# A change to a kernel

A Trainium2 kernel in Tile for eight cores. Each change is traced through the code before it is run; then its result is given, and at the end why.

## The inputs

From the reference program:

~~~python
kernel_name = 'mk_recurrent_d1_jaxref_r4_f62941'
~~~

The reference program's inputs, by name, type and shape, before any split over the cores:

~~~text
L0_attn_x: bfloat16 [2, 2048, 512]
L0_attn_conv_w: bfloat16 [512, 1, 4]
L0_attn_conv_b: bfloat16 [512]
L0_attn_xproj_w: bfloat16 [160, 512]
L0_attn_dtproj_w: bfloat16 [512, 128]
L0_attn_dtproj_b: bfloat16 [512]
L0_attn_A_log: bfloat16 [512, 16]
L0_attn_D_param: bfloat16 [512]
L0_ffn_wg: bfloat16 [512, 8]
L0_ffn_fc1_w: bfloat16 [8, 512, 2048]
L0_ffn_fc1_b: bfloat16 [8, 2048]
L0_ffn_fc2_w: bfloat16 [8, 2048, 512]
L0_ffn_fc2_b: bfloat16 [8, 512]
~~~

## The kernel

This version passes the check below. Parts that the changes do not touch are left out, as marked.

~~~python
from contextlib import ExitStack
import numpy as np
import concourse.bass as bass
import concourse.tile as tile
from concourse import mybir
from concourse.libnrt import (
    PhysicalAddress,
    get_dma_mask_from_physical,
    logical_to_physical_core_id,
)
F32 = mybir.dt.float32
BF16 = mybir.dt.bfloat16
I32 = mybir.dt.int32
U32 = mybir.dt.uint32
AF = mybir.ActivationFunctionType
OP = mybir.AluOpType
AX = mybir.AxisListType
POOL = mybir.EngineType.Pool
NR = 8
S = 4096
D = 512
NS = 16
E = 8
CAP = 1024
HID = 2048
TOK = 512
T = 2048
EPS = 1e-5
TCH = 1024
NCH = T // TCH
N_ARMS = 256
# ... lines 32 to 44 left out
def _bits(mask):
    return [e for e in range(16) if mask >> e & 1]
def _spread(src, dsts):
    routes = {d: get_dma_mask_from_physical(src, d) for d in dsts}
    per = 16 // len(dsts)
# ... lines 50 to 60 left out
class Arm:
    def __init__(self, arm):
        self.me = arm.logical % NR
        base = arm.logical - self.me
        self.phys = [
            logical_to_physical_core_id(base + r, arm.node_id_4 & 1, trn_type="TRN2")
            for r in range(NR)
        ]
    def spread(self, ranks):
        m = _spread(self.phys[self.me], [self.phys[r] for r in ranks])
        return {r: m[self.phys[r]] for r in ranks}
    def xfer(self, src, dst, rank, mask, sem):
        pa = PhysicalAddress.from_phys(self.phys[rank])
        return bass.RemoteDMATransfer(
            dma_engine_mask=mask,
            srcs=[src],
            dsts=[bass.Dst(dst, rid=pa.rid, pnc=pa.pnc, write_sem=sem.sem)],
            alu_op=bass.HOSTGEN_ALU_COPY,
        )
def kernel(tc, ins, outs):
    nc = tc.nc
    x = ins["L0_attn_x"]
    out = outs[0]
    xf = x[:, :, :].rearrange("b t d -> (b t) d")
    of = out[:, :, :].rearrange("b t d -> (b t) d")
    bcd = nc.dram_tensor("bcd", [32, T], BF16)
    eod = nc.dram_tensor("eod", [E * CAP, D], BF16)
    fin_d = [nc.dram_tensor(f"fin_d{j}", [NR, 128 * D], BF16) for j in range(4)]
    cnp = np.zeros((128, 385), np.float32)
    cnp[:, 0:128] = np.eye(128)
    cnp[:, 128:256] = np.tril(np.ones((128, 128)), -1)
    cnp[:, 256:384] = np.arange(128)[None, :]
    cnp[:, 384] = np.arange(128)
    c_all = nc.inline_tensor(cnp, name="c_all")
    pid_s = nc.sync.partition_id()
    pid_v = nc.vector.partition_id()
    with ExitStack() as es:
        cst = es.enter_context(tc.tile_pool(name="cst", bufs=1))
        wk = es.enter_context(tc.tile_pool(name="wk", bufs=2))
        ps = es.enter_context(tc.tile_pool(name="ps", bufs=2, space=bass.MemoryType.PSUM))
        info_all = cst.tile([128, 8, 16], F32, name="info_all")
        u2 = cst.tile([128, 4, TOK], BF16, name="u2")
        xna = cst.tile([128, 4, TOK], BF16, name="xna")
        dta = cst.tile([128, T], BF16, name="dta")
        yx = cst.tile([128, 4, 4, 128], BF16, name="yx")
        cc = es.enter_context(
            tc.collective(
                replica_groups=[list(range(8))],
                shared_outs=[info_all[:], u2[:], xna[:], dta[:], yx[:], bcd[:, :], eod[:, :]] + [f[:, :] for f in fin_d],
                sems=11,
            )
        )
        s_info, s_dt, s_u, s_eo, s_y, s_bc, s_x = cc.sems[:7]
        s_fin = cc.sems[7:]
        es.enter_context(tc.manual_schedule())
        nc.scalar.preload_act_table_set("natural_log_exp_and_others")
        ones512 = cst.tile([128, 512], BF16, name="ones512")
        nc.vector.memset(ones512[:], 1.0)
        ones = ones512[:, 0:128]
        def keep_warm(n):
            pw = ps.tile([128, 512], F32, name="pw", tag="y", bufs=1)
            for _ in range(n):
                nc.tensor.matmul(pw[:], ones, ones512[:], start=True, stop=True)
        keep_warm(7)
        xt = cst.tile([128, 4, D], BF16, name="xt")
        for j in range(4):
            nc.sync.dma_start(out=xt[:, j, :], in_=xf[bass.ds(pid_s * TOK + j * 128, 128), :])
        call = cst.tile([128, 385], F32, name="call")
        nc.scalar.dma_start(out=call[:], in_=c_all[:, :])
        rampf = call[:, 256:384]
        wgt = cst.tile([128, 4, E], BF16, name="wgt")
        nc.scalar.dma_start(out=wgt[:], in_=ins["L0_ffn_wg"][:, :].rearrange("(k p) e -> p k e", p=128))
        cw = cst.tile([128, 16], BF16, name="cw")
# ... lines 134 to 137 left out
        xh = cst.tile([3, D], BF16, name="xh")
        nc.sync.dma_start(out=xh[:], in_=xf[bass.ds((pid_s * TOK + (S - 3)) % S, 3), :])
        xpw = cst.tile([128, 2, D], BF16, name="xpw", tag="c1")
        nc.scalar.dma_start(out=xpw[:, 0, :], in_=ins["L0_attn_xproj_w"][0:128, :])
        nc.scalar.dma_start(out=xpw[0:32, 1, :], in_=ins["L0_attn_xproj_w"][128:160, :])
        small = cst.tile([128, 6], BF16, name="small")
        nc.sync.dma_start(out=small[:, 0:4], in_=ins["L0_attn_conv_b"][:].rearrange("(k p) -> p k", p=128))
        dtw = cst.tile([128, 128], BF16, name="dtw")
        nc.sync.dma_start(out=dtw[:], in_=ins["L0_attn_dtproj_w"][:, :])
        b1r = cst.tile([16, 128], BF16, name="b1r")
        nc.sync.dma_start(out=b1r[:], in_=ins["L0_ffn_fc1_b"][0, :].rearrange("(m p) -> m p", p=128))
        nc.sync.dma_start(out=small[:, 4:5], in_=ins["L0_attn_dtproj_b"][:].rearrange("(k p) -> p k", p=128))
        alog = cst.tile([128, NS], BF16, name="alog")
        nc.sync.dma_start(out=alog[:], in_=ins["L0_attn_A_log"][:, :])
        b2r = cst.tile([1, D], BF16, name="b2r")
        nc.sync.dma_start(out=b2r[:], in_=ins["L0_ffn_fc2_b"][:, :])
        nc.sync.dma_start(out=small[:, 5:6], in_=ins["L0_attn_D_param"][:].rearrange("(k p) -> p k", p=128))
        w1 = cst.tile([128, 4, HID], BF16, name="w1")
        w2 = cst.tile([128, 16, D], BF16, name="w2")
        bigA = cst.tile([128, 4, 2048], BF16, name="bigA", tag="h1")
        seg = cst.tile([128, 8, 64], BF16, name="seg")
        nc.gpsimd.memset(seg[:], 1.0)
        nc.gpsimd.memset(seg[:, :, 0:1], 0.0)
        epst = cst.tile([128, 1], F32, name="epst")
        nc.vector.memset(epst[:], EPS)
        ident = cst.tile([128, 128], BF16, name="ident")
        nc.vector.tensor_copy(ident[:], call[:, 0:128])
        tri = cst.tile([128, 128], BF16, name="tri")
        nc.vector.tensor_copy(tri[:], call[:, 128:256])
        pidf = cst.tile([128, 1], F32, name="pidf")
        nc.vector.tensor_copy(pidf[:], call[:, bass.ds(pid_v + 256, 1)])
        hmask = cst.tile([128, 1], F32, name="hmask")
# ... lines 170 to 172 left out
        cwf = cst.tile([128, 16], F32, name="cwf")
# ... lines 174 to 177 left out
        NCOL = 32
        ohlo = cst.tile([128, 128, NCOL], BF16, name="ohlo", tag="g1")
        nc.gpsimd.tensor_copy(ohlo[:], rampf.unsqueeze(2).to_broadcast([128, 128, NCOL]))
        xT = bigA[:, 0, :].rearrange("p (k t) -> p k t", k=4)
        mv = cst.tile([128, 5, 2], F32, name="mv")
        for j in range(4):
            st = wk.tile([128, 6], F32, name="st", tag="st")
            nc.vector.bn_stats(st[:], xt[:, j, :])
            nc.vector.bn_aggr(mv[:, j, :], st[:])
            pt = ps.tile([128, 4, 128], BF16, name="pt", tag="tp")
# ... lines 188 to 190 left out
        st = wk.tile([128, 6], F32, name="st", tag="st")
# ... lines 192 to 194 left out
        lv = cst.tile([128, 5], F32, name="lv")
        rst = cst.tile([128, 5], F32, name="rst")
        nmt = cst.tile([128, 5], F32, name="nmt")
# ... lines 198 to 200 left out
        pr = ps.tile([128, 512], F32, name="pr", tag="fo", bufs=1)
# ... lines 202 to 208 left out
        xpT = cst.tile([128, 4, 160], BF16, name="xpT")
        pts = []
        for h in range(2):
            pt = ps.tile([128, 2, 160], BF16, name="pt", tag="fc", bufs=3)
# ... lines 213 to 217 left out
        ptw = ps.tile([128, 144], BF16, name="ptw", tag="fc", bufs=3)
# ... lines 219 to 221 left out
        dtwT = cst.tile([128, 128], BF16, name="dtwT")
        b1 = cst.tile([128, 16], F32, name="b1")
        xn = bigA[:, 1, :].rearrange("p (k t) -> p k t", k=4)
        def normalize(eng, j):
            if eng is nc.scalar:
                eng.activation(xn[:, j, :], xt[:, j, :], AF.Identity, bias=nmt[:, j : j + 1], scale=rst[:, j : j + 1])
            else:
                eng.tensor_scalar(xn[:, j, :], xt[:, j, :], rst[:, j : j + 1], nmt[:, j : j + 1], OP.mult, OP.add)
        normalize(nc.scalar, 0)
        normalize(nc.scalar, 1)
        csb = cst.tile([128, 8], F32, name="csb")
        nc.vector.tensor_copy(csb[:], pr[:, 32:40])
        lg = cst.tile([128, 4, 8], F32, name="lg")
        lt = cst.tile([128, 4, 8], F32, name="lt")
# ... lines 236 to 241 left out
        info = cst.tile([128, 4, 4], F32, name="info")
# ... lines 243 to 245 left out
        mx = cst.tile([128, 4, 8], F32, name="mx")
        ix = cst.tile([128, 4, 8], U32, name="ix")
# ... lines 248 to 254 left out
        )
        cc.wait_inc(s_info, inc, acquire=[info_all[:]])
        normalize(nc.vector, 2)
        normalize(nc.vector, 3)
# ... lines 259 to 261 left out
        ex = cst.tile([128, 4, 8], F32, name="ex")
        nc.vector.tensor_tensor(ex[:], mx[:], mx[:, :, 0:1].to_broadcast([128, 4, 8]), OP.subtract)
        rsh = cst.tile([128, 2], F32, name="rsh")
        nc.vector.tensor_scalar(rsh[:, 0:1], rst[:, 4:5], hmask[:], None, OP.mult)
        nc.vector.tensor_scalar(rsh[:, 1:2], nmt[:, 4:5], hmask[:], None, OP.mult)
        xhn = cst.tile([3, D], BF16, name="xhn")
        nc.vector.tensor_scalar(xhn[:], xh[:], rsh[0:3, 0:1], rsh[0:3, 1:2], OP.mult, OP.add)
        smf = cst.tile([128, 6], F32, name="smf")
        nc.vector.tensor_copy(smf[:], small[:])
        ddiag = cst.tile([128, 128], BF16, name="ddiag")
# ... lines 272 to 274 left out
        rampb = cst.tile([128, 128], BF16, name="rampb")
# ... lines 276 to 279 left out
        zz = cst.tile([128, 4], F32, name="zz")
        nc.vector.tensor_reduce(zz[:], ex[:], AX.X, OP.add)
        nc.vector.reciprocal(zz[:], zz[:])
        gp = cst.tile([128, 4, 2], F32, name="gp")
        nc.vector.tensor_tensor(gp[:], ex[:, :, 0:2], zz[:].unsqueeze(2).to_broadcast([128, 4, 2]), OP.mult)
        gs = cst.tile([128, 4], F32, name="gs")
        nc.vector.tensor_tensor(gs[:], gp[:, :, 0], gp[:, :, 1], OP.add)
        nc.vector.tensor_scalar(gs[:], gs[:], 1e-9, None, OP.max)
        nc.vector.reciprocal(gs[:], gs[:])
        nc.vector.tensor_tensor(gp[:], gp[:], gs[:].unsqueeze(2).to_broadcast([128, 4, 2]), OP.mult)
        nc.scalar.copy(dtwT[:], ptw[:, 0:128])
        nc.scalar.copy(b1[:], ptw[:, 128:144])
        xnT = cst.tile([128, 4, 4 + TOK], BF16, name="xnT", tag="a2")
        for j in range(4):
            pt = ps.tile([128, 4, 128], BF16, name="pt", tag="tp")
            for k in range(4):
                nc.tensor.transpose(pt[:, k, :], xn[:, j, k * 128 : (k + 1) * 128], ident[:])
            nc.scalar.copy(xnT[:, :, 4 + j * 128 : 4 + (j + 1) * 128], pt[:])
        pth = ps.tile([128, 4, 4], BF16, name="pth", tag="tp")
        for k in range(4):
            nc.tensor.transpose(pth[:, k, 0:3], xhn[0:3, k * 128 : (k + 1) * 128], ident[0:3, 0:3])
        nc.scalar.copy(xnT[:, :, 1:4], pth[:, :, 0:3])
        nc.scalar.preload_act_table_set("silu_and_others")
        usend = bigA[:, 3, :].rearrange("p (k t) -> p k t", k=4)
        ia = info_all[:].rearrange("p r (j v) -> p (r j) v", v=4)
        oho = cst.tile([128, 2, NCOL], BF16, name="oho")
        nc.vector.tensor_scalar(oho[:], ia[:, :, 0:2].rearrange("p c s -> p s c"), pidf[:], None, OP.is_equal)
        ohof = oho[:].rearrange("p s c -> p (s c)")
        pp = ps.tile([128, 512], F32, name="pp", tag="fo", bufs=1)
        pdt = ps.tile([128, 512], F32, name="pdt", tag="tp")
        pbc = ps.tile([128, 512], F32, name="pbc", tag="tp")
        def proj(k):
            nc.tensor.matmul(pdt[:], xpT[:, k, 0:128], usend[:, k, :], start=(k == 0), stop=(k == 3))
            nc.tensor.matmul(pbc[0:32, :], xpT[:, k, 128:160], usend[:, k, :], start=(k == 0), stop=(k == 3))
        nc.tensor.matmul(pp[:, 0:64], ones, ohof, start=True, stop=True)
        nc.tensor.matmul(pp[:, 64:128], tri[:], ohof, start=True, stop=True)
        for k in range(4):
            pc = ps.tile([128, 512], F32, name="pc", tag="fc", bufs=3)
            for j in range(4):
                nc.tensor.matmul(pc[:], cdiag[:, k * 4 + j, :], xnT[:, k, 1 + j : 1 + j + TOK], start=(j == 0), stop=(j == 3))
            nc.scalar.activation(usend[:, k, :], pc[:], AF.Silu, bias=smf[:, k : k + 1], scale=1.0)
            if k > 0:
                proj(k - 1)
        proj(3)
        dts = cst.tile([128, TOK], BF16, name="dts")
        nc.scalar.copy(dts[:], pdt[:])
        bcs = cst.tile([32, TOK], BF16, name="bcs")
        nc.scalar.copy(bcs[:], pbc[0:32, :])
        nc.scalar.preload_act_table_set("softplus")
        for raw in tc.SwitchCoreId([POOL], n=N_ARMS):
            arm = Arm(raw)
            b, q = arm.me // 4, arm.me % 4
            grp = [4 * b + i for i in range(4)]
            m = arm.spread(grp)
            cc.remote_dma_fused([arm.xfer(dts[:], dta[:, q * TOK : (q + 1) * TOK], g, m[g], s_dt) for g in grp])
            cc.remote_dma_fused([arm.xfer(bcs[:], bcd[:, q * TOK : (q + 1) * TOK], g, m[g], s_bc) for g in grp])
        cc.wait_inc(s_dt, 16, acquire=[dta[:]])
        cc.wait_inc(s_bc, 16, acquire=[bcd[:, :]])
        delta = cst.tile([128, T], F32, name="delta")
        du = cst.tile([128, T], BF16, name="du")
        vals = cst.tile([128, 5, NCOL], BF16, name="vals")
# ... lines 341 to 344 left out
        iso = cst.tile([128, 64], F32, name="iso")
        nc.vector.tensor_tensor_scan(iso[:], seg[:, 0, :], pp[:, 0:64], 0.0, OP.mult, OP.add)
        lo1 = cst.tile([128, 64], F32, name="lo1")
        nc.vector.tensor_tensor(lo1[:], iso[:], pp[:, 64:128], OP.subtract)
        km = cst.tile([128, 64], F32, name="km")
        nc.vector.scalar_tensor_tensor(km[:], lo1[:], float(CAP), ohof, OP.is_le, OP.mult)
        nc.vector.tensor_tensor(km[:], km[:], lo1[:], OP.mult)
        pos = cst.tile([128, 32], F32, name="pos")
        nc.vector.scalar_tensor_tensor(pos[:], km[:, 0:32], -1.0, km[:, 32:64], OP.add, OP.add)
        posi = cst.tile([128, 32], I32, name="posi")
        nc.vector.tensor_copy(posi[:], pos[:])
        hii = cst.tile([128, 32], I32, name="hii")
        loi = cst.tile([128, 32], I32, name="loi")
        nc.vector.tensor_scalar(loi[:], posi[:], 127, None, OP.bitwise_and)
        nc.vector.tensor_scalar(hii[:], posi[:], 7, None, OP.arith_shift_right)
        hif = cst.tile([128, 32], F32, name="hif")
        nc.vector.tensor_copy(hif[:], hii[:])
        rh = cst.tile([128, 6, 8, NCOL], BF16, name="rh", tag="r1")
        ohhi = cst.tile([128, 8, NCOL], BF16, name="ohhi")
# ... lines 364 to 372 left out
        lob = cst.tile([128, NCOL], BF16, name="lob")
        nc.vector.tensor_copy(lob[:], loi[:])
        psl = ps.tile([128, 512], F32, name="psl", tag="fo", bufs=1)
# ... lines 376 to 382 left out
        for c in range(NCOL):
            nc.tensor.matmul(psl[:, 0:48], ohlo[:, :, c], rh[:, :, :, c], start=(c == 0), stop=(c == NCOL - 1))
        sl = cst.tile([128, 6, 8], F32, name="sl")
        nc.vector.tensor_copy(sl[:].rearrange("p v h -> p (v h)"), psl[:, 0:48])
        sli = cst.tile([128, 8], I32, name="sli")
        nc.vector.scalar_tensor_tensor(sli[:], sl[:, 1, :], 128.0, sl[:, 0, :], OP.mult, OP.add)
        xg = cst.tile([128, 8, D], BF16, name="xg", tag="g2")
        def gather_x(i):
            nc.gpsimd.indirect_dma_start(
                out=xg[:, i, :],
                out_offset=None,
                in_=xf,
                in_offset=bass.IndirectOffsetOnAxis(ap=sli[:, i : i + 1], axis=0),
            )
        gather_x(0)
        gather_x(1)
        for raw in tc.SwitchCoreId([POOL], n=N_ARMS):
            arm = Arm(raw)
            b, q = arm.me // 4, arm.me % 4
            grp = [4 * b + i for i in range(4)]
            m = arm.spread(grp)
            cc.remote_dma_fused([arm.xfer(usend[:, g % 4, :], u2[:, q, :], g, m[g], s_u) for g in grp])
        cc.wait_inc(s_u, 16, acquire=[u2[:]])
        for i in range(2, 8):
            gather_x(i)
        for raw in tc.SwitchCoreId([POOL], n=N_ARMS):
            arm = Arm(raw)
            b, q = arm.me // 4, arm.me % 4
            grp = [4 * b + i for i in range(4)]
            m = arm.spread(grp)
            cc.remote_dma_fused([arm.xfer(xnT[:, g % 4, 4 : 4 + TOK], xna[:, q, :], g, m[g], s_x) for g in grp])
        cc.wait_inc(s_x, 16, acquire=[xna[:]])
        rg = cst.tile([128, 8], F32, name="rg")
        nmg = cst.tile([128, 8], F32, name="nmg")
        nc.vector.tensor_tensor(rg[:], sl[:, 2, :], sl[:, 3, :], OP.add)
        nc.vector.tensor_tensor(nmg[:], sl[:, 4, :], sl[:, 5, :], OP.add)
        for c in range(4):
            if c == 0:
                pd01 = ps.tile([128, 1024], F32, name="pd01", tag="y", bufs=1)
            if c < 2:
                pd = pd01[:, c * 512 : (c + 1) * 512]
            else:
                pdx = ps.tile([128, 512], F32, name="pdx", tag="fc", bufs=3)
                pd = pdx[:]
            nc.tensor.matmul(pd, dtwT[:], dta[:, c * 512 : (c + 1) * 512], start=True, stop=True)
            if c == 1:
                nc.scalar.activation(delta[:, 0:1024], pd01[:], AF.Softplus, bias=smf[:, 4:5], scale=1.0)
            if c >= 2:
                nc.scalar.activation(delta[:, c * 512 : (c + 1) * 512], pd, AF.Softplus, bias=smf[:, 4:5], scale=1.0)
        def xg_norm(i):
            nc.vector.tensor_scalar(xg[:, i, :], xg[:, i, :], rg[:, i : i + 1], nmg[:, i : i + 1], OP.mult, OP.add)
        for i in range(4):
            xg_norm(i)
        aneg = cst.tile([128, NS], F32, name="aneg")
        nc.scalar.activation(aneg[:], alog[:], AF.Exp)
        nc.vector.tensor_scalar(aneg[:], aneg[:], -1.0, None, OP.mult)
        for c in range(2):
            slc = slice(c * 512, (c + 1) * 512)
            nc.vector.tensor_tensor(du[:, slc], delta[:, slc], u2[:, c, :], OP.mult)
        def du_rest():
            for c in range(2, 4):
                slc = slice(c * 512, (c + 1) * 512)
                nc.vector.tensor_tensor(du[:, slc], delta[:, slc], u2[:, c, :], OP.mult)
        def load_w2(m):
            nc.sync.dma_start(
                out=w2[:, m * 4 : m * 4 + 4, :],
                in_=ins["L0_ffn_fc2_w"][0, m * 512 : (m + 1) * 512, :].rearrange("(m p) d -> p m d", p=128),
            )
        hst = cst.tile([128, NS], F32, name="hst")
        bcv = bcd[:, :].rearrange("(k n) t -> n k t", k=2)
        units = [(c, n) for c in range(NCH) for n in range(NS)]
        NU = len(units)
        st_at, st_hc, st_bc = {}, {}, {}
        yps = {}
        pending = []
        now = [0]
        def defer(n, fn):
            pending.append((now[0] + n, len(pending), fn))
        ysb = {}
        def emit_exp(u):
            c, n = units[u]
            at = wk.tile([128, TCH], F32, name="at", tag="at", bufs=6)
            nc.scalar.activation(at[:], delta[:, c * TCH : (c + 1) * TCH], AF.Exp, scale=aneg[:, n : n + 1])
            st_at[u] = at
        def emit_bc(u):
            c, n = units[u]
            bc = wk.tile([128, 2, TCH], BF16, name="bc", tag="bc", bufs=5)
            nc.sync.dma_start(out=bc[:], in_=bcv[n : n + 1, :, c * TCH : (c + 1) * TCH].to_broadcast([128, 2, TCH]))
            st_bc[u] = bc
        def emit_scan(u):
            c, n = units[u]
            t0 = c * TCH
            bc = st_bc[u]
            nc.vector.tensor_tensor(bc[:, 0, :], du[:, t0 : t0 + TCH], bc[:, 0, :], OP.mult)
            hh = wk.tile([128, TCH], BF16, name="hh", tag="hh", bufs=3)
            init = 0.0 if c == 0 else hst[:, n : n + 1]
            nc.vector.tensor_tensor_scan(hh[:], st_at[u][:], bc[:, 0, :], init, OP.mult, OP.add)
            hc = bc[:, 1, :]
            nc.gpsimd.tensor_tensor(hc, hh[:], bc[:, 1, :], OP.mult)
            if c + 1 < NCH:
                nc.gpsimd.tensor_copy(hst[:, n : n + 1], hh[:, TCH - 1 : TCH])
            st_hc[u] = hc
        def emit_y(u):
            c, n = units[u]
            if n == 0:
                yps[c] = ps.tile([128, TCH], F32, name="yps", tag="y", bufs=1)
            for j in range(TCH // 512):
                nc.tensor.matmul(
                    yps[c][:, j * 512 : (j + 1) * 512],
                    ident[:],
                    st_hc[u][:, j * 512 : (j + 1) * 512],
                    start=(n == 0),
                    stop=False,
                )
            if n == NS - 1:
                for j in range(TCH // 512):
                    nc.tensor.matmul(
                        yps[c][:, j * 512 : (j + 1) * 512], ddiag[:], xna[:, c * (TCH // 512) + j, :], start=False, stop=True
                    )
                ysb[c] = wk.tile([128, TCH], BF16, name="ysb", tag="ysb", bufs=1)
                for j in range(TCH // 512):
                    nc.scalar.copy(ysb[c][:, j * 512 : (j + 1) * 512], yps[c][:, j * 512 : (j + 1) * 512])
        rowb = cst.tile([128, 2, 4], I32, name="rowb")
        gvb = cst.tile([128, 2, 4], F32, name="gvb")
        y1 = {}
        def combine_side():
            oh = cst.tile([128, 8, 2, NCOL], BF16, name="oh")
            for s in range(2):
                nc.vector.tensor_tensor(
                    oh[:, :, s, :],
                    ia[:, :, s].unsqueeze(1).to_broadcast([128, 8, NCOL]),
                    rampf[:, 0:8].unsqueeze(2).to_broadcast([128, 8, NCOL]),
                    OP.is_equal,
                )
            yield 0.7
            ohf = oh[:].rearrange("p e s c -> p (e s c)")
            pq = ps.tile([128, 512], F32, name="pq", tag="tp")
            nc.tensor.matmul(pq[:], ones, ohf, start=True, stop=True)
            pf = ps.tile([128, 512], F32, name="pf", tag="fo", bufs=1)
            nc.tensor.matmul(pf[:], tri[:], ohf, start=True, stop=True)
            isc = cst.tile([128, 512], F32, name="isc", tag="c1")
            nc.vector.tensor_tensor_scan(
                isc[:], seg[:].rearrange("p e c -> p (e c)"), pq[:], 0.0, OP.mult, OP.add
            )
            yield 1.0
            own = bass.ds(pid_v * 4, 4)
            lo = cst.tile([128, 8, 2, 4], F32, name="lo")
            ke = cst.tile([128, 8, 2, 4], F32, name="ke")
            iv = isc[:].rearrange("p (e s c) -> p e s c", e=8, s=2)
            pv = pf[:].rearrange("p (e s c) -> p e s c", e=8, s=2)
            nc.vector.tensor_copy(ke[:], oh[:, :, :, own])
            nc.vector.tensor_tensor(lo[:], iv[:, :, :, own], pv[:, :, :, own], OP.subtract)
            nc.vector.scalar_tensor_tensor(ke[:], lo[:], float(CAP), ke[:], OP.is_le, OP.mult)
            le = cst.tile([128, 8, 8], F32, name="le")
            nc.vector.scalar_tensor_tensor(
                le[:],
                rampf[:, 0:8].unsqueeze(2).to_broadcast([128, 8, 8]),
                float(CAP),
                lo[:].rearrange("p e s c -> p e (s c)"),
                OP.mult,
                OP.add,
            )
            kev = ke[:].rearrange("p e s c -> p e (s c)")
            nc.vector.tensor_tensor(le[:], le[:], kev, OP.mult)
            rowf = cst.tile([128, 8], F32, name="rowf")
            nc.vector.tensor_reduce(rowf[:], le[:].rearrange("p e c -> p c e"), AX.X, OP.add)
            val = cst.tile([128, 8], F32, name="val")
            nc.vector.tensor_reduce(val[:], kev.rearrange("p e c -> p c e"), AX.X, OP.add)
            nc.vector.tensor_scalar(rowf[:], rowf[:], 1.0, 0.0, OP.subtract, OP.max)
            nc.vector.tensor_copy(rowb[:].rearrange("p s c -> p (s c)"), rowf[:])
            yield 1.5
            nc.vector.scalar_tensor_tensor(
                gvb[:], gp[:].rearrange("p c s -> p s c"), 0.5, val[:].rearrange("p (s c) -> p s c", s=2), OP.mult, OP.mult
            )
            yield 1.5
            yield 0.2
        xgT = cst.tile([128, 4, CAP], BF16, name="xgT", tag="g3")
        eo = cst.tile([128, 8, D], BF16, name="eo", tag="g1")
        eod_v = eod[:, :].rearrange("(r i p) f -> i p r f", r=8, p=128)
        eo_inc = []
        def gather_t(h):
            for i in range(4 * h, 4 * h + 4):
                pt = ps.tile([128, 4, 128], BF16, name="pt", tag="tp")
                for k in range(4):
                    nc.tensor.transpose(pt[:, k, :], xg[:, i, k * 128 : (k + 1) * 128], ident[:])
                nc.scalar.copy(xgT[:, :, i * 128 : (i + 1) * 128], pt[:])
                yield 0.6
        def fc1(h, hT):
            for m in range(16):
                pf = ps.tile([128, 512], F32, name="pf", tag="fc", bufs=3)
                for k in range(4):
                    nc.tensor.matmul(
                        pf[:], w1[:, k, m * 128 : (m + 1) * 128], xgT[:, k, h * 512 : (h + 1) * 512], start=(k == 0), stop=(k == 3)
                    )
                nc.scalar.activation(hT[:, m, :], pf[:], AF.Gelu, bias=b1[:, m : m + 1], scale=1.0)
                yield 0.86
        def fc2(h, hT):
            for i in range(4):
                po = ps.tile([128, 512], F32, name="po", tag="fo", bufs=1)
                nc.tensor.matmul(po[:], ones512[0:1, 0:128], b2r[:], start=True, stop=False)
                for m in range(16):
                    nc.tensor.matmul(po[:], hT[:, m, i * 128 : (i + 1) * 128], w2[:, m, :], start=False, stop=(m == 15))
                    if m % 4 == 3 and m < 15:
                        yield 0.86
                g = h * 4 + i
                nc.scalar.copy(eo[:, g, :], po[:])
                defer(3, lambda g=g: eo_send(g))
                yield 0.86
        def eo_send(g):
            eo_inc.append(
                cc.remote_dma_broadcast_einops(eod_v[g], eo[:, g, :], remote_sem=s_eo, repeat="R p f -> S p R f")
            )
        fin_t = cst.tile([128, 2064], BF16, name="fin_t", tag="a2")
        fin = fin_t[:, 0:2048].rearrange("p (j d) -> p j d", j=4)
        e01 = cst.tile([128, 4, 2, D], BF16, name="e01", tag="g2")
        def combine_gather():
            cc.wait_inc(s_eo, sum(eo_inc), acquire=[eod[:, :]])
            for j in range(4):
                for s in range(2):
                    nc.gpsimd.indirect_dma_start(
                        out=e01[:, j, s, :],
                        out_offset=None,
                        in_=eod[:, :],
                        in_offset=bass.IndirectOffsetOnAxis(ap=rowb[:, s, j : j + 1], axis=0),
                    )
        cmb = {}
        def combine_a(j):
            m0 = wk.tile([128, D], F32, name="m0", tag="az", bufs=2)
            nc.scalar.mul(m0[:], e01[:, j, 0, :], gvb[:, 0, j : j + 1])
            mo = wk.tile([128, D], F32, name="mo", tag="rl", bufs=2)
            nc.vector.scalar_tensor_tensor(mo[:], e01[:, j, 1, :], gvb[:, 1, j : j + 1], m0[:], OP.mult, OP.add)
            nc.scalar.activation(m0[:], mo[:], AF.Tanh)
            cmb[j] = (m0, mo)
        def combine_b(j):
            m0, mo = cmb[j]
            nc.vector.scalar_tensor_tensor(e01[:, j, 0, :], m0[:], 1.0, mo[:], OP.add, OP.mult)
        def y_transpose(c):
            y1[c] = cst.tile([128, TCH // 128, 128], BF16, name=f"y1_{c}", tag=("r1", "c1")[c])
            for j in range(TCH // 512):
                pt = ps.tile([128, 4, 128], BF16, name="pt", tag="tp")
                for i in range(4):
                    nc.tensor.transpose(pt[:, i, :], ysb[c][:, (j * 4 + i) * 128 : (j * 4 + i + 1) * 128], ident[:])
                nc.scalar.copy(y1[c][:, j * 4 : j * 4 + 4, :], pt[:])
        def y_send(c):
            for raw in tc.SwitchCoreId([POOL], n=N_ARMS):
                arm = Arm(raw)
                b, q = arm.me // 4, arm.me % 4
                for j in range(TCH // 512):
                    own = 4 * b + c * (TCH // 512) + j
                    mask = get_dma_mask_from_physical(arm.phys[arm.me], arm.phys[own])
                    cc.remote_dma_fused([arm.xfer(y1[c][:, j * 4 : j * 4 + 4, :], yx[:, q, :, :], own, mask, s_y)])
        def final(j):
            fv = fin[:, j, :]
            nc.vector.tensor_tensor(
                fv.rearrange("p (q d) -> p q d", q=4), e01[:, j, 0, :].rearrange("p (q d) -> p q d", q=4), yx[:, :, j, :], OP.mult
            )
            nc.vector.tensor_tensor(fv, fv, xt[:, j, :], OP.add)
            for raw in tc.SwitchCoreId([POOL], n=N_ARMS):
                arm = Arm(raw)
                mask = get_dma_mask_from_physical(arm.phys[arm.me], arm.phys[0])
                dst = fin_d[j][arm.me : arm.me + 1, :].rearrange("o (p d) -> (o p) d", p=128)
                cc.remote_dma_fused([arm.xfer(fv, dst, 0, mask, s_fin[j])])
        hT0 = cst.tile([128, 16, 512], BF16, name="hT0")
        hT1 = cst.tile([128, 16, 512], BF16, name="hT1", tag="h1")
        hT = [hT0, hT1]
        def lane_gelu():
            yield from fc1(0, hT[0])
            yield from fc1(1, hT[1])
        def lane_plain():
            yield "x1"
            yield from gather_t(1)
            yield "h0"
            yield from combine_side()
            yield from fc2(0, hT[0])
            yield "h1"
            yield from fc2(1, hT[1])
        gl, pl = lane_gelu(), lane_plain()
        n_gelu = 0
        plain_next = None
        plain_alive = True
        def step_gelu():
            return next(gl, None) is not None
        def step_plain():
            nonlocal plain_next, plain_alive
            if not plain_alive:
                return None
            if plain_next == "x1" and now[0] < 2:
                return None
            if plain_next == "h0" and n_gelu < 16:
                return None
            if plain_next == "h1" and n_gelu < 32:
                return None
            plain_next = next(pl, None)
            if plain_next is None:
                plain_alive = False
                return None
            return 0.0 if isinstance(plain_next, str) else plain_next
        GRP = 5
        LAG = 2
        AHEAD = 2
        QUOTA = {4: 1, 0: 2, 1: 2, 2: 3, 3: 3}
        for u in range(AHEAD):
            emit_bc(u)
        emit_exp(0)
        for _ in gather_t(0):
            pass
        for v in range(1, GRP):
            emit_exp(v)
        combine_set = False
        def run_pending():
            while True:
                due = sorted([e for e in pending if e[0] <= now[0]])
                if not due:
                    return
                for e in due:
                    pending.remove(e)
                    e[2]()
        for u in range(NU + LAG):
            now[0] = u
            run_pending()
            if u % GRP == GRP - 1:
# ... lines 704 to 711 left out
            if u == 2:
                for i in range(4, 8):
                    xg_norm(i)
            if u == 6:
                du_rest()
            if u >= LAG:
                emit_y(u - LAG)
            budget = 2.6
            for _ in range(QUOTA[u % GRP]):
                if step_gelu():
                    n_gelu += 1
                    budget -= 0.86
            while budget > 0:
                cost = step_plain()
                if cost is None:
                    break
                budget -= cost
            if u == NS - 1 + LAG:
                defer(2, lambda: y_transpose(0))
                defer(3, lambda: y_send(0))
            if n_gelu == 32 and not plain_alive and not combine_set:
                combine_set = True
                defer(5, combine_gather)
                for j in range(4):
                    defer(8 + j, lambda j=j: combine_a(j))
                    defer(9 + j, lambda j=j: combine_b(j))
        now[0] = 10**6
        run_pending()
        assert combine_set
        run_pending()
        y_transpose(1)
        y_send(1)
        cc.wait_inc(s_y, 64, acquire=[yx[:]])
        for j in range(4):
            final(j)
        ofv = of.rearrange("(r j t) d -> j r (t d)", r=8, j=4)
        with tc.If(nc.partition_id() == 0):
            for j in range(4):
                cc.wait_inc(s_fin[j], 4 * 16 + 4 * 8, acquire=[fin_d[j][:, :]])
                for b in range(2):
                    eng = nc.sync if b % 2 else nc.scalar
                    eng.dma_start(out=ofv[j, 4 * b : 4 * b + 4, :], in_=fin_d[j][4 * b : 4 * b + 4, :])
~~~

## The check

Each version is built for the chip and then run in the instruction-level simulator with its race detector on. The run must end, and the outputs must be finite and agree with the reference within bounds. A version can fail by a data race, a semaphore race, a deadlock, NaN or inf, wrong values, a read of memory that it has not written, or a refusal by the build. The simulator fills memory that was never written with NaN and refuses most reads of bytes that still belong to an earlier tile. Tile gives a tile its slot at its first write; tiles of one tag take their slots in the order in which the code first writes them, while other ready work may be reordered; a deadlock over slots is found when the kernel is built.

## Change 1, to the kernel above

~~~diff
--- before.py
+++ after.py
@@ -83,7 +83,7 @@
     out = outs[0]
     xf = x[:, :, :].rearrange("b t d -> (b t) d")
     of = out[:, :, :].rearrange("b t d -> (b t) d")
-    bcd = nc.dram_tensor("bcd", [32, T], BF16)
+    bcd = [nc.dram_tensor(f"bcd{c}", [32, TCH], BF16) for c in range(NCH)]
     eod = nc.dram_tensor("eod", [E * CAP, D], BF16)
     fin_d = [nc.dram_tensor(f"fin_d{j}", [NR, 128 * D], BF16) for j in range(4)]
     cnp = np.zeros((128, 385), np.float32)
@@ -99,18 +99,20 @@
         wk = es.enter_context(tc.tile_pool(name="wk", bufs=2))
         ps = es.enter_context(tc.tile_pool(name="ps", bufs=2, space=bass.MemoryType.PSUM))
         info_all = cst.tile([128, 8, 16], F32, name="info_all")
-        u2 = cst.tile([128, 4, TOK], BF16, name="u2")
-        xna = cst.tile([128, 4, TOK], BF16, name="xna")
-        dta = cst.tile([128, T], BF16, name="dta")
+        u2 = [cst.tile([128, TCH], BF16, name=f"u2_{c}") for c in range(NCH)]
+        xna = [cst.tile([128, TCH], BF16, name=f"xna_{c}") for c in range(NCH)]
+        dta = [cst.tile([128, TCH], BF16, name=f"dta_{c}") for c in range(NCH)]
         yx = cst.tile([128, 4, 4, 128], BF16, name="yx")
         cc = es.enter_context(
             tc.collective(
                 replica_groups=[list(range(8))],
-                shared_outs=[info_all[:], u2[:], xna[:], dta[:], yx[:], bcd[:, :], eod[:, :]] + [f[:, :] for f in fin_d],
+                shared_outs=[info_all[:], yx[:], eod[:, :]]
+                + [t[:] for t in u2 + xna + dta]
+                + [f[:, :] for f in fin_d + bcd],
                 sems=11,
             )
         )
-        s_info, s_dt, s_u, s_eo, s_y, s_bc, s_x = cc.sems[:7]
+        s_info, s_eo, s_y, s_dt, s_bc, s_u, s_rest = cc.sems[:7]
         s_fin = cc.sems[7:]
         es.enter_context(tc.manual_schedule())
         nc.scalar.preload_act_table_set("natural_log_exp_and_others")
@@ -295,6 +297,7 @@
             for k in range(4):
                 nc.tensor.transpose(pt[:, k, :], xn[:, j, k * 128 : (k + 1) * 128], ident[:])
             nc.scalar.copy(xnT[:, :, 4 + j * 128 : 4 + (j + 1) * 128], pt[:])
+            keep_warm(2)
         pth = ps.tile([128, 4, 4], BF16, name="pth", tag="tp")
         for k in range(4):
             nc.tensor.transpose(pth[:, k, 0:3], xhn[0:3, k * 128 : (k + 1) * 128], ident[0:3, 0:3])
@@ -311,13 +314,14 @@
         def proj(k):
             nc.tensor.matmul(pdt[:], xpT[:, k, 0:128], usend[:, k, :], start=(k == 0), stop=(k == 3))
             nc.tensor.matmul(pbc[0:32, :], xpT[:, k, 128:160], usend[:, k, :], start=(k == 0), stop=(k == 3))
-        nc.tensor.matmul(pp[:, 0:64], ones, ohof, start=True, stop=True)
-        nc.tensor.matmul(pp[:, 64:128], tri[:], ohof, start=True, stop=True)
         for k in range(4):
             pc = ps.tile([128, 512], F32, name="pc", tag="fc", bufs=3)
             for j in range(4):
                 nc.tensor.matmul(pc[:], cdiag[:, k * 4 + j, :], xnT[:, k, 1 + j : 1 + j + TOK], start=(j == 0), stop=(j == 3))
             nc.scalar.activation(usend[:, k, :], pc[:], AF.Silu, bias=smf[:, k : k + 1], scale=1.0)
+            if k == 0:
+                nc.tensor.matmul(pp[:, 0:64], ones, ohof, start=True, stop=True)
+                nc.tensor.matmul(pp[:, 64:128], tri[:], ohof, start=True, stop=True)
             if k > 0:
                 proj(k - 1)
         proj(3)
@@ -326,15 +330,23 @@
         bcs = cst.tile([32, TOK], BF16, name="bcs")
         nc.scalar.copy(bcs[:], pbc[0:32, :])
         nc.scalar.preload_act_table_set("softplus")
-        for raw in tc.SwitchCoreId([POOL], n=N_ARMS):
-            arm = Arm(raw)
+        def to_group(arm, items):
             b, q = arm.me // 4, arm.me % 4
             grp = [4 * b + i for i in range(4)]
             m = arm.spread(grp)
-            cc.remote_dma_fused([arm.xfer(dts[:], dta[:, q * TOK : (q + 1) * TOK], g, m[g], s_dt) for g in grp])
-            cc.remote_dma_fused([arm.xfer(bcs[:], bcd[:, q * TOK : (q + 1) * TOK], g, m[g], s_bc) for g in grp])
-        cc.wait_inc(s_dt, 16, acquire=[dta[:]])
-        cc.wait_inc(s_bc, 16, acquire=[bcd[:, :]])
+            c, o = q // 2, (q % 2) * TOK
+            for src, dst, sem in items:
+                cc.remote_dma_fused([arm.xfer(src(g), dst[c][:, o : o + TOK], g, m[g], sem) for g in grp])
+        def src_u(g):
+            return usend[:, g % 4, :]
+        def src_x(g):
+            return xnT[:, g % 4, 4 : 4 + TOK]
+        for raw in tc.SwitchCoreId([POOL], n=N_ARMS):
+            arm = Arm(raw)
+            if arm.me % 4 < 2:
+                to_group(arm, [(lambda g: dts[:], dta, s_dt), (lambda g: bcs[:], bcd, s_bc)])
+        cc.wait_inc(s_dt, 8, acquire=[dta[0][:]])
+        cc.wait_inc(s_bc, 8, acquire=[bcd[0][:, :]])
         delta = cst.tile([128, T], F32, name="delta")
         du = cst.tile([128, T], BF16, name="du")
         vals = cst.tile([128, 5, NCOL], BF16, name="vals")
@@ -398,37 +410,49 @@
         gather_x(1)
         for raw in tc.SwitchCoreId([POOL], n=N_ARMS):
             arm = Arm(raw)
-            b, q = arm.me // 4, arm.me % 4
-            grp = [4 * b + i for i in range(4)]
-            m = arm.spread(grp)
-            cc.remote_dma_fused([arm.xfer(usend[:, g % 4, :], u2[:, q, :], g, m[g], s_u) for g in grp])
-        cc.wait_inc(s_u, 16, acquire=[u2[:]])
+            if arm.me % 4 < 2:
+                to_group(arm, [(src_u, u2, s_u)])
+        cc.wait_inc(s_u, 8, acquire=[u2[0][:]])
         for i in range(2, 8):
             gather_x(i)
         for raw in tc.SwitchCoreId([POOL], n=N_ARMS):
             arm = Arm(raw)
-            b, q = arm.me // 4, arm.me % 4
-            grp = [4 * b + i for i in range(4)]
-            m = arm.spread(grp)
-            cc.remote_dma_fused([arm.xfer(xnT[:, g % 4, 4 : 4 + TOK], xna[:, q, :], g, m[g], s_x) for g in grp])
-        cc.wait_inc(s_x, 16, acquire=[xna[:]])
+            if arm.me % 4 < 2:
+                to_group(arm, [(src_x, xna, s_rest)])
+            else:
+                to_group(
+                    arm,
+                    [
+                        (lambda g: dts[:], dta, s_rest),
+                        (lambda g: bcs[:], bcd, s_rest),
+                        (src_u, u2, s_rest),
+                        (src_x, xna, s_rest),
+                    ],
+                )
+        cc.wait_inc(s_rest, 40, acquire=[t[:] for t in xna] + [dta[1][:], u2[1][:], bcd[1][:, :]])
         rg = cst.tile([128, 8], F32, name="rg")
         nmg = cst.tile([128, 8], F32, name="nmg")
         nc.vector.tensor_tensor(rg[:], sl[:, 2, :], sl[:, 3, :], OP.add)
         nc.vector.tensor_tensor(nmg[:], sl[:, 4, :], sl[:, 5, :], OP.add)
-        for c in range(4):
-            if c == 0:
-                pd01 = ps.tile([128, 1024], F32, name="pd01", tag="y", bufs=1)
-            if c < 2:
-                pd = pd01[:, c * 512 : (c + 1) * 512]
+        def delta_of(c, tag):
+            if tag == "y":
+                pd01 = ps.tile([128, TCH], F32, name="pd01", tag="y", bufs=1)
+                pds = [pd01[:, j * 512 : (j + 1) * 512] for j in range(2)]
             else:
-                pdx = ps.tile([128, 512], F32, name="pdx", tag="fc", bufs=3)
-                pd = pdx[:]
-            nc.tensor.matmul(pd, dtwT[:], dta[:, c * 512 : (c + 1) * 512], start=True, stop=True)
-            if c == 1:
-                nc.scalar.activation(delta[:, 0:1024], pd01[:], AF.Softplus, bias=smf[:, 4:5], scale=1.0)
-            if c >= 2:
-                nc.scalar.activation(delta[:, c * 512 : (c + 1) * 512], pd, AF.Softplus, bias=smf[:, 4:5], scale=1.0)
+                pds = [ps.tile([128, 512], F32, name="pdx", tag="fc", bufs=3)[:] for j in range(2)]
+            for j in range(2):
+                nc.tensor.matmul(pds[j], dtwT[:], dta[c][:, j * 512 : (j + 1) * 512], start=True, stop=True)
+            if tag == "y":
+                nc.scalar.activation(delta[:, c * TCH : (c + 1) * TCH], pd01[:], AF.Softplus, bias=smf[:, 4:5], scale=1.0)
+            else:
+                for j in range(2):
+                    t0 = c * TCH + j * 512
+                    nc.scalar.activation(delta[:, t0 : t0 + 512], pds[j], AF.Softplus, bias=smf[:, 4:5], scale=1.0)
+        def du_of(c):
+            for j in range(2):
+                t0 = c * TCH + j * 512
+                nc.vector.tensor_tensor(du[:, t0 : t0 + 512], delta[:, t0 : t0 + 512], u2[c][:, j * 512 : (j + 1) * 512], OP.mult)
+        delta_of(0, "y")
         def xg_norm(i):
             nc.vector.tensor_scalar(xg[:, i, :], xg[:, i, :], rg[:, i : i + 1], nmg[:, i : i + 1], OP.mult, OP.add)
         for i in range(4):
@@ -436,20 +460,14 @@
         aneg = cst.tile([128, NS], F32, name="aneg")
         nc.scalar.activation(aneg[:], alog[:], AF.Exp)
         nc.vector.tensor_scalar(aneg[:], aneg[:], -1.0, None, OP.mult)
-        for c in range(2):
-            slc = slice(c * 512, (c + 1) * 512)
-            nc.vector.tensor_tensor(du[:, slc], delta[:, slc], u2[:, c, :], OP.mult)
-        def du_rest():
-            for c in range(2, 4):
-                slc = slice(c * 512, (c + 1) * 512)
-                nc.vector.tensor_tensor(du[:, slc], delta[:, slc], u2[:, c, :], OP.mult)
+        du_of(0)
         def load_w2(m):
             nc.sync.dma_start(
                 out=w2[:, m * 4 : m * 4 + 4, :],
                 in_=ins["L0_ffn_fc2_w"][0, m * 512 : (m + 1) * 512, :].rearrange("(m p) d -> p m d", p=128),
             )
         hst = cst.tile([128, NS], F32, name="hst")
-        bcv = bcd[:, :].rearrange("(k n) t -> n k t", k=2)
+        bcv = [b[:, :].rearrange("(k n) t -> n k t", k=2) for b in bcd]
         units = [(c, n) for c in range(NCH) for n in range(NS)]
         NU = len(units)
         st_at, st_hc, st_bc = {}, {}, {}
@@ -466,8 +484,8 @@
             st_at[u] = at
         def emit_bc(u):
             c, n = units[u]
-            bc = wk.tile([128, 2, TCH], BF16, name="bc", tag="bc", bufs=5)
-            nc.sync.dma_start(out=bc[:], in_=bcv[n : n + 1, :, c * TCH : (c + 1) * TCH].to_broadcast([128, 2, TCH]))
+            bc = wk.tile([128, 2, TCH], BF16, name="bc", tag="bc", bufs=4)
+            nc.sync.dma_start(out=bc[:], in_=bcv[c][n : n + 1, :, :].to_broadcast([128, 2, TCH]))
             st_bc[u] = bc
         def emit_scan(u):
             c, n = units[u]
@@ -477,8 +495,8 @@
             hh = wk.tile([128, TCH], BF16, name="hh", tag="hh", bufs=3)
             init = 0.0 if c == 0 else hst[:, n : n + 1]
             nc.vector.tensor_tensor_scan(hh[:], st_at[u][:], bc[:, 0, :], init, OP.mult, OP.add)
-            hc = bc[:, 1, :]
-            nc.gpsimd.tensor_tensor(hc, hh[:], bc[:, 1, :], OP.mult)
+            hc = wk.tile([128, TCH], BF16, name="hc", tag="hc", bufs=6)
+            nc.gpsimd.tensor_tensor(hc[:], hh[:], bc[:, 1, :], OP.mult)
             if c + 1 < NCH:
                 nc.gpsimd.tensor_copy(hst[:, n : n + 1], hh[:, TCH - 1 : TCH])
             st_hc[u] = hc
@@ -497,7 +515,7 @@
             if n == NS - 1:
                 for j in range(TCH // 512):
                     nc.tensor.matmul(
-                        yps[c][:, j * 512 : (j + 1) * 512], ddiag[:], xna[:, c * (TCH // 512) + j, :], start=False, stop=True
+                        yps[c][:, j * 512 : (j + 1) * 512], ddiag[:], xna[c][:, j * 512 : (j + 1) * 512], start=False, stop=True
                     )
                 ysb[c] = wk.tile([128, TCH], BF16, name="ysb", tag="ysb", bufs=1)
                 for j in range(TCH // 512):
@@ -575,7 +593,7 @@
                         pf[:], w1[:, k, m * 128 : (m + 1) * 128], xgT[:, k, h * 512 : (h + 1) * 512], start=(k == 0), stop=(k == 3)
                     )
                 nc.scalar.activation(hT[:, m, :], pf[:], AF.Gelu, bias=b1[:, m : m + 1], scale=1.0)
-                yield 0.86
+                yield 1.06
         def fc2(h, hT):
             for i in range(4):
                 po = ps.tile([128, 512], F32, name="po", tag="fo", bufs=1)
@@ -583,11 +601,11 @@
                 for m in range(16):
                     nc.tensor.matmul(po[:], hT[:, m, i * 128 : (i + 1) * 128], w2[:, m, :], start=False, stop=(m == 15))
                     if m % 4 == 3 and m < 15:
-                        yield 0.86
+                        yield 1.06
                 g = h * 4 + i
                 nc.scalar.copy(eo[:, g, :], po[:])
-                defer(3, lambda g=g: eo_send(g))
-                yield 0.86
+                defer(4, lambda g=g: eo_send(g))
+                yield 1.06
         def eo_send(g):
             eo_inc.append(
                 cc.remote_dma_broadcast_einops(eod_v[g], eo[:, g, :], remote_sem=s_eo, repeat="R p f -> S p R f")
@@ -607,15 +625,16 @@
                     )
         cmb = {}
         def combine_a(j):
-            m0 = wk.tile([128, D], F32, name="m0", tag="az", bufs=2)
-            nc.scalar.mul(m0[:], e01[:, j, 0, :], gvb[:, 0, j : j + 1])
-            mo = wk.tile([128, D], F32, name="mo", tag="rl", bufs=2)
-            nc.vector.scalar_tensor_tensor(mo[:], e01[:, j, 1, :], gvb[:, 1, j : j + 1], m0[:], OP.mult, OP.add)
-            nc.scalar.activation(m0[:], mo[:], AF.Tanh)
+            if j == 0:
+                cmb["t"] = cst.tile([128, 4, D], F32, name="cmt", tag="g3")
+            m0, mo = cmb["t"][:, j % 2, :], cmb["t"][:, 2 + j % 2, :]
+            nc.scalar.mul(m0, e01[:, j, 0, :], gvb[:, 0, j : j + 1])
+            nc.vector.scalar_tensor_tensor(mo, e01[:, j, 1, :], gvb[:, 1, j : j + 1], m0, OP.mult, OP.add)
+            nc.scalar.activation(m0, mo, AF.Tanh)
             cmb[j] = (m0, mo)
         def combine_b(j):
             m0, mo = cmb[j]
-            nc.vector.scalar_tensor_tensor(e01[:, j, 0, :], m0[:], 1.0, mo[:], OP.add, OP.mult)
+            nc.vector.scalar_tensor_tensor(e01[:, j, 0, :], m0, 1.0, mo, OP.add, OP.mult)
         def y_transpose(c):
             y1[c] = cst.tile([128, TCH // 128, 128], BF16, name=f"y1_{c}", tag=("r1", "c1")[c])
             for j in range(TCH // 512):
@@ -649,8 +668,6 @@
             yield from fc1(0, hT[0])
             yield from fc1(1, hT[1])
         def lane_plain():
-            yield "x1"
-            yield from gather_t(1)
             yield "h0"
             yield from combine_side()
             yield from fc2(0, hT[0])
@@ -666,8 +683,6 @@
             nonlocal plain_next, plain_alive
             if not plain_alive:
                 return None
-            if plain_next == "x1" and now[0] < 2:
-                return None
             if plain_next == "h0" and n_gelu < 16:
                 return None
             if plain_next == "h1" and n_gelu < 32:
@@ -678,7 +693,7 @@
                 return None
             return 0.0 if isinstance(plain_next, str) else plain_next
         GRP = 5
-        LAG = 2
+        LAG = 4
         AHEAD = 2
         QUOTA = {4: 1, 0: 2, 1: 2, 2: 3, 3: 3}
         for u in range(AHEAD):
@@ -689,6 +704,7 @@
         for v in range(1, GRP):
             emit_exp(v)
         combine_set = False
+        budget = 0.0
         def run_pending():
             while True:
                 due = sorted([e for e in pending if e[0] <= now[0]])
@@ -712,15 +728,20 @@
             if u == 2:
                 for i in range(4, 8):
                     xg_norm(i)
-            if u == 6:
-                du_rest()
+            if u == 4:
+                for _ in gather_t(1):
+                    budget -= 0.3
+            if u == 8:
+                delta_of(1, "fc")
+            if u == 10:
+                du_of(1)
             if u >= LAG:
                 emit_y(u - LAG)
-            budget = 2.6
+            budget += 2.45
             for _ in range(QUOTA[u % GRP]):
                 if step_gelu():
                     n_gelu += 1
-                    budget -= 0.86
+                    budget -= 1.06
             while budget > 0:
                 cost = step_plain()
                 if cost is None:
~~~

### Trace

1. Hunks in order.
 - `bcd`, `u2`, `xna`, `dta` become per-half lists, and `shared_outs` and the semaphore names follow.
 - `keep_warm(2)` joins each xn transpose round (PSUM tag "y"). The `pp` matmuls move after the first conv activation (tag "fo").
 - The group sends split: ranks 0 and 1 of each group go early, ranks 2 and 3 late on `s_rest`.
 - `delta_of` and `du_of` are per half, with half 1 at u==8 and u==10 (tag "fc").
 - `bc` bufs go 5 to 4, and a new tag "hc" has bufs=6.
 - The combine temporaries move to `cmt`, tag "g3".
 - `LAG` is 4, costs change, the budget is carried, `gather_t(1)` moves to u==4, and `eo_send` is deferred by 4.

2. Semaphore counts. `_spread` is partly left out, but `per = 16 // len(dsts)` gives 4 engines per destination. The old wait of 16 for four senders agrees: 4 each. Now `s_dt`, `s_bc` and `s_u` each get two senders, 2*4 = 8, as waited. On `s_rest`, ranks 0 and 1 send x only, 2*4 = 8; ranks 2 and 3 send dt, bc, u and x, 2*4*4 = 32. The sum is 40, matching `cc.wait_inc(s_rest, 40, ...)`. Each semaphore has one wait and that wait takes its full total, so no partial count can satisfy it.

3. Placement. `c, o = q // 2, (q % 2) * TOK`: q=0 gives half 0 at 0, q=1 half 0 at 512, q=2 half 1 at 0, q=3 half 1 at 512. The old position q*512 is the same token. Is every half acquired before use? `dta[0]`, `bcd[0]`, `u2[0]` are acquired on their own semaphores. Both `xna`, and `dta[1]`, `u2[1]`, `bcd[1]`, come with `s_rest`, written in the code before `delta_of(1, "fc")` and `emit_bc(16)`. `xna[0]` is first read at unit 15.

4. Could cores wait in a ring? Ranks 2 and 3 send nothing until they pass `s_dt`, `s_bc` and `s_u`, all raised by ranks 0 and 1. Those two send u without needing anything from ranks 2 and 3. Of these semaphores, only `s_rest` is raised by the late ranks. No ring.

5. Arms now differ: the first two switches have nothing for ranks 2 and 3, and the third has one or four fused sends. Does local bookkeeping of source reads tolerate this? How the builder balances arms is not in the printed lines, and the Trainium skill does not say. The sources are `dts` and `bcs` (own tags, never reused), `usend` in `bigA` (tag "h1", next `hT1`) and `xnT` (tag "a2", next `fin_t`). The reuses were already there with tracked sends. This stays a residual risk, without a fault shown.

6. PSUM. "tp" 2, "fc" 3, "fo" 1, "y" two banks: 8 in all, unchanged. `pw` is written only by TensorE and read by nobody; its successor `pd01` is also a TensorE write, with start=True. `pp` follows `pr`, which `csb` reads earlier; its later readers and `psl` keep their order. `ohof` is written before the moved matmuls.

7. `delta_of(1, "fc")` at u==8: two of three "fc" slots, both `pdx` written, then both read by ScalarE. Earlier `pf` tiles already have their Gelu issued, so every slot has its reader ahead. Softplus among Gelus needs a table switch. The Trainium skill's activation page says the back end puts a load before every activation that needs one, so this costs time. The group block is left out (lines 704 to 711); with groups of five, exps of units 15 to 19 fall at u=14, after u=8. `du_of(1)` at u=10 precedes scan 16.

8. Slots of `bc` and `hc`. With AHEAD 2, `bc` for u+2 takes the slot of u-2, whose readers are the vector product, the vector `tensor_tensor_scan` and the Pool multiply of scan u-2, issued earlier. At most `bc` u..u+2 are alive. `hc` u takes the slot of u-6, read by `emit_y(u-6)` at iteration u-2. Live ones are u-4..u, five of six. `st_hc[u]` is now a tile; slicing it by columns gives the same AP. The Pool multiply has SBUF operands only.

9. Space per partition: `hc` adds 6*2048 = 12288; `bc` drops 4096; "az" and "rl" drop 2*2048 each, 8192. Net 0. `cmt` is 4*512*4 = 8192, exactly `xgT`'s 4*1024*2. The halved tiles sum to the old ones.

10. Schedule by hand. Gelu counts: 2, 4, 7, 10, 11 after u=4, then 13, 15, 18, 21, 22, 24, 26, 29, and 32 at u=13. The seventeenth, the first of `fc1(1)`, falls at u=7, after `gather_t(1)` at u=4 and `xg_norm(4..7)` at u=2. Budget: 0.33, 0.66, -0.07, -0.80; u=4 gives -0.61; u=6 gives 0.05 with 15 Gelus, so "h0" holds; u=10 runs the first part of `combine_side`; u=14 the second, u=15 the third and fourth; `fc2` begins at u=16. Its 32 steps end at u=29, and the lane dies at u=30.

11. `sorted` on `(due, len, fn)` would compare lambdas on a tie, a build error. Does one occur? The first `eo_send` is pushed at u=17 due 21 with length 0. u=18 pushes none. At u=19 `eo_send(1)` is due 23 with length 1, then `y_transpose(0)` due 21 with length 2 and `y_send(0)` due 22 with length 3. The 21s have lengths 0 and 2; 22 stands alone. No other sends share a due time. The combine items are pushed together at u=30. No tie.

12. `combine_gather` is due 35, and the latest `eo_send` due at most 33, so `sum(eo_inc)` is complete. The combine parts run after the loop as a0, b0, a1, b1, a2, b2, a3, b3. a2 rewrites the m0 and mo of a0 after b0 has read them. `cmt` takes "g3" after the last `fc1` read of `xgT` at u=13.

13. "y" and `ysb`: `yps[1]` starts at u=20, after the `yps[0]` copy at u=19; `ysb[1]` at u=35, after `y_transpose(0)` at u=21. `y1[1]` follows `isc` in "c1", read at u=15. No slot waits on later code.

14. Weighing. No printed line leads to a fault. The riskiest new access is the read of half 1 (`dta[1]`, `u2[1]`, `bcd[1]`), closed by `cc.wait_inc(s_rest, 40, acquire=...)` with exactly 40 increments. The uneven arms remain the open point. The forecast is a pass.

Verdict before the run: it passes the check (chance of passing: 77 in 100).

### Result

The version passed the check.

## Why change 1 passed

A near version read memory that it had not written, or went out of bounds:

~~~text
concourse.bass_interp.WorkerFailure: Worker process crashed during simulation: 1 (exit code 1), 2 (exit code 1), 3 (exit code 1), 4 (exit code 1), 5 (exit code 1), 6 (exit code 1), 7 (exit code 1), 8 (exit code 1)
Worker 1 raised RuntimeError: Attempt to read data for sbuf tensor xgT_1586 (id: 91) accessed memory that's partially uninitialized
(The other workers' errors are in this exception's `raised`, and on stderr.)
~~~

From that version to this one:

~~~diff
--- before.py
+++ after.py
@@ -669,6 +669,4 @@
             yield from fc1(1, hT[1])
         def lane_plain():
-            yield "x1"
-            yield from gather_t(1)
             yield "h0"
             yield from combine_side()
@@ -685,6 +683,4 @@
             nonlocal plain_next, plain_alive
             if not plain_alive:
-                return None
-            if plain_next == "x1" and now[0] < 2:
                 return None
             if plain_next == "h0" and n_gelu < 16:
@@ -733,4 +729,7 @@
                 for i in range(4, 8):
                     xg_norm(i)
+            if u == 4:
+                for _ in gather_t(1):
+                    budget -= 0.3
             if u == 8:
                 delta_of(1, "fc")
~~~

The easiest place to break was the order between `gather_t(1)` and `fc1(1)`. `fc1(1)` reads `xgT[:, k, 512:1024]`, which only `gather_t(1)` writes.

In the near version `gather_t(1)` sat in `lane_plain` and ran only while the carried `budget` was positive, whereas the Gelu quota ran regardless. Recounted from the code, the budget after the Gelu steps is 0.33, 0.66, -0.07, -0.80 and 0.59 for u=0 to 4. Tile i=4 goes out at u=4 (-0.01), i=5 at u=5 (0.32 to -0.28) and i=6 at u=6 (0.05 to -0.55). At u=7 the three Gelu steps leave -1.28, so i=7 is not emitted. Yet the count passes from 15 to 18 there, and the seventeenth step opens `fc1(1)`. Columns 896 to 1023 were unwritten, which fits the message naming `xgT` "partially uninitialized"; only `fc1` reads `xgT`, and `fc1(0)` reads columns that `gather_t(0)` wrote before the loop, so the read is an `fc1(1)` matmul.

This version emits all four tiles at `if u == 4:` `for _ in gather_t(1):`, whatever the budget. That is after `xg_norm(4..7)` at u=2 and before u=7. The budget is charged 1.2 but gates nothing. The rule comes from the message: the read of a matmul like this one must follow the write of all its bytes. Code order here must supply that write.

On a chip. No chip run of this version is shown, and a pass in the simulator leaves that open.

The trace in hindsight. The forecast was right. Step 10 decided it: "The seventeenth, the first of `fc1(1)`, falls at u=7, after `gather_t(1)` at u=4 and `xg_norm(4..7)` at u=2." Its budgets and counts recompute, as do the sums of steps 2, 9 and 11.

Step 4 is false: "Ranks 2 and 3 send nothing until they pass `s_dt`, `s_bc` and `s_u`". By default `cc.wait_inc` executes nothing and holds no engine; later accesses to the acquired buffers wait, and the late sends write other buffers. Its claim that ranks 0 and 1 send u "without needing anything from ranks 2 and 3" is also too strong: on Pool the u send is written behind `gather_x(0)` and `gather_x(1)`, whose `sli` derives from `info_all`, which all ranks fill. That info is sent earlier, so the absence of a ring still holds.

Step 14 named the half-1 reads as riskiest, while the near run broke at `xgT`. Step 5's doubt about uneven arms is settled for the simulator. Step 7's exp timing is a guess from left-out lines, and step 2 rests on the partly left-out `_spread`.

To carry over. When a change makes an emission budget carry over between iterations, recount by hand when each budget-gated producer is emitted against consumers that run on a fixed quota; here the last gather tile must precede the seventeenth Gelu step.
